# A change to a kernel

A Trainium2 kernel in Tile for eight cores. Each change is traced through the code before it is run; then its result is given, and at the end why.

## The kernel

This version passes the check below.

~~~python
import math
import concourse.bass as bass
from concourse import mybir
ALL = ("core_a", "core_b", "hbm")
F32 = mybir.dt.float32
F16 = mybir.dt.float16
BF = mybir.dt.bfloat16
I32 = mybir.dt.int32
A = mybir.ActivationFunctionType
OP = mybir.AluOpType
AX = mybir.AxisListType
ET = mybir.EngineType
NT, E, C = 4, 8, 128
NS = E * C
EPS = 1e-5
def input_shard_spec():
    return {
        "x": (ALL, None, None),
        "ctx_1024": (ALL, None, None),
        "L0_ffn_w1": (ALL, None, None),
        "L0_ffn_w2": (ALL, None, None),
        "L0_ffn_ln_g": (ALL, None),
        "L0_ffn_ln_b": (ALL, None),
        "L0_ffn_b1": (ALL, None),
        "L1_ffn_w1": (ALL, None, None),
        "L1_ffn_w2": (ALL, None, None),
        "L1_ffn_b1": (ALL, None),
    }
def kernel(tc, ins, outs):
    nc = tc.nc
    v, s, g, pe = nc.vector, nc.scalar, nc.gpsimd, nc.tensor
    out = outs[0]
    with (
        tc.sbuf_pool(name="c", bufs=1) as cp,
        tc.sbuf_pool(name="w", bufs=3) as wp,
        tc.psum_pool(name="pm", bufs=2) as pm,
        tc.psum_pool(name="ph", bufs=3) as ph,
        tc.psum_pool(name="py", bufs=2) as py,
        tc.psum_pool(name="pacc", bufs=1) as pacc,
    ):
        def ct(shape, dt, name):
            return cp.tile(shape, dt, name=name)
        def bank(name):
            return pm.tile([128, 512], F32, name=name, tag="pm")
        def bank2(name):
            return ph.tile([128, 512], F32, name=name, tag="pp")
        tok = lambda ap: ap.rearrange("b s d -> (b s) d").rearrange("(T p j) d -> p T j d", p=128, j=2)
        xb = ct([128, NT, 128], BF, "xb")
        cb = ct([128, NT, 128], BF, "cb")
        w1n = ct([128, 4, 128], BF, "w1n")
        w2n = ct([128, 512], BF, "w2n")
        wqkv = ct([128, 6, 128], BF, "wqkv")
        cols = ct([128, 8], BF, "cols")
        gt = ct([128, 4], BF, "gt")
        gc = ct([128, 4], F32, "gc")
        Mx = ct([128, 128], BF, "Mx")
        bvb = ct([128, 2, 128], BF, "bvb")
        b1r = ct([1, 2, 512], BF, "b1r")
        cen = ct([8, 128], BF, "cen")
        wgr = ct([16, 128], BF, "wgr")
        wg = ct([8, 16], BF, "wg")
        b2b = ct([128, 2, E, 128], BF, "b2b")
        w1o = ct([128, 512], BF, "w1o")
        mine = ct([128, 2, 1024], BF, "mine")
        ident = ct([128, 128], BF, "ident")
        ones = ct([128, 128], BF, "ones")
        U = ct([128, 128], BF, "U")
        Cm = ct([128, 128], BF, "Cm")
        identh = ct([128, 128], F16, "identh")
        iotah = ct([128, NS], F16, "iotah")
        sli = ct([128, E], I32, "sli")
        slot = ct([128, E], F32, "slot")
        fi = ct([128, E], F32, "fi")
        rev = ct([128, NT, E], F32, "rev")
        ec = ct([128, NT, E], BF, "ec")
        eps1 = ct([128, 1], F32, "eps1")
        eps2 = ct([128, 1], F32, "eps2")
        one = ct([128, 1], F32, "one")
        negm = ct([128, 128], BF, "negm")
        posm = ct([128, 128], BF, "posm")
        lnsc = ct([128, 1], F32, "lnsc")
        glb = ct([128, 2], F32, "glb")
        gcol = ct([128, 1], F32, "gcol")
        tg = ct([128, 4], F32, "tg")
        every = ct([128, 2, E, 1024], BF, "every")
        GT = ct([128, 2, 128], BF, "GT")
        u = ct([128, 2], BF, "u")
        wvT = ct([128, 2, 128], BF, "wvT")
        V = ct([128, 2, 4, 128], BF, "V")
        cT = ct([128, 2, 4, 64], BF, "cT")
        Kt = ct([128, 2, 2, 4, 64], BF, "Kt")
        UC = ct([128, 2, 2, 64], F32, "UC")
        gw = ct([128, 2, 2, E], BF, "gw")
        order = tc.manual_schedule(engines={ET.PE, ET.DVE, ET.Activation, ET.Pool, ET.SP})
        order.__enter__()
        nc.sync.dma_start(out=xb[:].rearrange("p (T j) d -> p T j d", j=2), in_=tok(ins["x"][:, :, :]))
        nc.scalar.dma_start(out=wqkv[:, 0, :], in_=ins["L0_xattn_Wq"][:, :])
        nc.sync.dma_start(out=wqkv[:, 1, :], in_=ins["L0_xattn_Wk"][:, :])
        nc.scalar.dma_start(out=cb[:].rearrange("p (T j) d -> p T j d", j=2), in_=tok(ins["ctx_1024"][:, :, :]))
        s.preload_act_table_set("natural_log_exp_and_others")
        nc.sync.dma_start(out=w1n[:], in_=ins["L0_ffn_w1"][0, :, :].rearrange("(p c) d -> p c d", c=4))
        nc.sync.dma_start(out=w2n[:], in_=ins["L0_ffn_w2"][0, :, :])
        nc.sync.dma_start(out=cols[:, 2:3], in_=ins["L0_ffn_ln_g"][:, :].rearrange("o d -> d o"))
        nc.sync.dma_start(out=wqkv[:, 2, :], in_=ins["L0_xattn_Wv"][:, :])
        nc.sync.dma_start(out=bvb[:, 0, :], in_=ins["L0_xattn_bv"][:].partition_broadcast(128))
        nc.sync.dma_start(out=cen[:], in_=ins["L0_ffn_centroids"][:, :])
        nc.sync.dma_start(out=wg[:], in_=ins["L1_ffn_wg"][:, :])
        nc.sync.dma_start(out=wgr[:], in_=ins["L1_ffn_wg_red"][:, :])
        nc.sync.dma_start(out=b2b[:, 0, :, :], in_=ins["L0_ffn_b2"][:, :].partition_broadcast(128))
        nc.sync.dma_start(out=wqkv[:, 3, :], in_=ins["L1_xattn_Wq"][:, :])
        nc.sync.dma_start(out=wqkv[:, 4, :], in_=ins["L1_xattn_Wk"][:, :])
        nc.sync.dma_start(out=wqkv[:, 5, :], in_=ins["L1_xattn_Wv"][:, :])
        nc.sync.dma_start(out=cols[:, 1:2], in_=ins["L1_xattn_bq"][:].unsqueeze(1))
        nc.sync.dma_start(out=bvb[:, 1, :], in_=ins["L1_xattn_bv"][:].partition_broadcast(128))
        nc.sync.dma_start(out=w1o[:], in_=ins["L1_ffn_w1"][0, :, :])
        nc.sync.dma_start(out=mine[:, 1, 512:1024], in_=ins["L1_ffn_w2"][0, :, :].rearrange("(p c) d -> p (c d)", c=4))
        nc.sync.dma_start(out=b1r[:, 1, :], in_=ins["L1_ffn_b1"][:, :])
        nc.sync.dma_start(out=b2b[:, 1, :, :], in_=ins["L1_ffn_b2"][:, :].partition_broadcast(128))
        v.memset(ones[:], 1.0)
        v.memset(eps1[:], EPS)
        v.memset(eps2[:], EPS * EPS)
        v.memset(one[:], 1.0)
        v.memset(lnsc[:], -0.5 * math.log(128.0))
        v.memset(negm[:], -1.0 / 128)
        v.memset(posm[:], 1.0 / 128)
        g.affine_select(out=ident[:], in_=ones[:], compare_op=OP.is_equal, fill=0.0, base=0, pattern=[[-1, 128]], channel_multiplier=1)
        g.dma_start(out=cols[:, 0:1], in_=ins["L0_xattn_bq"][:].unsqueeze(1))
        g.dma_start(out=cols[:, 3:4], in_=ins["L0_ffn_ln_b"][:, :].rearrange("o d -> d o"))
        g.dma_start(out=b1r[:, 0, :], in_=ins["L0_ffn_b1"][:, :])
        g.dma_start(out=gt[:, 0:2], in_=ins["g_xattn"][:].partition_broadcast(128))
        g.dma_start(out=gt[:, 2:4], in_=ins["g_ffn"][:].partition_broadcast(128))
        g.tensor_scalar(Cm[:], ident[:], -1.0 / 128, None, OP.add)
        g.tensor_tensor(glb[:, 0:1], cols[:, 3:4], cols[:, 2:3], OP.subtract)
        g.tensor_scalar(glb[:, 0:1], glb[:, 0:1], 1.0 / 128, None, OP.mult)
        g.tensor_copy(gcol[:], cols[:, 2:3])
        g.tensor_scalar(Mx[:], ident[:], gcol[:], glb[:, 0:1], OP.mult, OP.add)
        g.tensor_scalar(gc[:], gt[:], 15.0, -15.0, OP.min, OP.max)
        g.affine_select(out=U[:], in_=ones[:], compare_op=OP.is_gt, fill=0.0, base=0, pattern=[[1, 128]], channel_multiplier=-1)
        g.iota(iotah[:], pattern=[[1, NS]], base=0, channel_multiplier=0, allow_small_or_imprecise_dtypes=True)
        def bank3(name):
            return py.tile([128, 512], F32, name=name, tag="py")
        def transposes(src, mk=None):
            pb = (mk or bank)("pm_t")[:].bitcast(BF)[:, 0:len(src) * 128].rearrange("p (a b) -> p a b", b=128)
            for i, a in enumerate(src):
                pe.transpose(pb[:, i, :], a, ident[:])
            return pb
        def halves(ap):
            return ap.rearrange("p (T j) d -> p j T d", j=2)
        def stats(st, mv, x, ts):
            for t in ts:
                v.bn_stats(st[:, t, :], x[:, t, :])
            for t in ts:
                v.bn_aggr(mv[:, t, :], st[:, t, :])
        def rsq(dst, src, mul, eps, bias=0.0):
            s.activation(dst, src, A.Ln, scale=mul, bias=eps)
            s.activation(dst, dst, A.Exp, scale=-0.5, bias=bias)
        def attn_weights_pe(l, mk):
            pg = mk("pm_g")
            pe.matmul(pg[:, 0:128], lhsT=wqkv[:, 3 * l + 1, :], rhs=wqkv[:, 3 * l, :], start=True, stop=True)
            pe.matmul(pg[:, 128:129], lhsT=wqkv[:, 3 * l + 1, :], rhs=cols[:, l:l + 1], start=True, stop=True)
            return pg
        def attn_weights(l, pg):
            gm = ct([128, 1], F32, f"gm{l}")
            v.reduce_sum(gm[:], pg[:, 0:128], axis=AX.X)
            v.tensor_scalar(gm[:], gm[:], -1.0 / 128, None, OP.mult)
            v.tensor_scalar(GT[:, l, :], pg[:, 0:128], gm[:], None, OP.add)
            v.tensor_copy(u[:, l:l + 1], pg[:, 128:129])
        def key_bias(l, mk, scale):
            pu = mk("pm_u")
            for T in range(2):
                for w in range(4):
                    pe.matmul(pu[32 * w:32 * w + 32, T * 64:T * 64 + 64], lhsT=u[:, l:l + 1].to_broadcast([128, 32]), rhs=cT[:, T, w, :], start=True, stop=True)
            s.activation(UC[:, l, :, :].rearrange("p T k -> p (T k)"), pu[:, 0:128], A.Identity, scale=scale)
        def values_t(l, mk):
            return transposes([wqkv[:, 3 * l + 2, :]], mk)
        def values(l, mk):
            pv = mk("pm_v")
            pe.matmul(pv[:].rearrange("p (w d) -> p w d", w=4), lhsT=posm[:], rhs=bvb[:, l, :].unsqueeze(1).to_broadcast([128, 4, 128]), start=True, stop=False, skip_group_check=True)
            for T in range(2):
                for w in range(4):
                    pe.matmul(pv[64 * T:64 * T + 64, w * 128:(w + 1) * 128], lhsT=cT[:, T, w, :], rhs=wvT[:, l, :], start=False, stop=True, skip_group_check=True)
            return pv
        def values_copy(l, pv):
            s.activation(V[:, l, :, :].rearrange("p q d -> p (q d)"), pv[:], A.Identity, scale=tg[:, l:l + 1])
        def scores(l, xT, j, mk):
            S = mk("pm_S")[:, 0:128].rearrange("p (T k) -> p T k", T=2)
            for T in range(2):
                for w in range(4):
                    pe.matmul(S[32 * w:32 * w + 32, T, :], lhsT=xT[:, j, T, 32 * w:32 * w + 32], rhs=Kt[:, l, T, w, :], start=True, stop=True)
            return S
        def nothing():
            pass
        def warm(n):
            heat = pacc.tile([128, 512], F32, name="heat", tag="acc")
            for _ in range(n):
                pe.matmul(heat[:, 0:128], lhsT=ident[:], rhs=ident[:], start=True, stop=True)
        def attend(l, x, S, r, name, fills):
            nm = ct([128, 2, 2], F32, name + "nm")
            Sd = ct([128, 2, 2, 64], F32, name + "Sd")
            Ex = ct([128, 2, 2, 64], BF, name + "E")
            sm = ct([128, 2, 2], F32, name + "sm")
            ETr = ct([128, 2, 128], BF, name + "ET")
            x2 = ct([128, NT, 128], BF, name + "x")
            for j in range(2):
                for T in range(2):
                    t = 2 * T + j
                    v.scalar_tensor_tensor(Sd[:, j, T, :], S[j][:, T, :], r[:, t:t + 1], UC[:, l, T, :], OP.mult, OP.add)
                v.reduce_max(nm[:, j, :], Sd[:, j, :, :], axis=AX.X, negate=True)
            for j in range(2):
                for T in range(2):
                    s.activation(Ex[:, j, T, :], Sd[:, j, T, :], A.Exp, bias=nm[:, j, T:T + 1])
                fills[j]()
                pt = transposes([Ex[:, j, :, :].rearrange("p a b -> p (a b)")])
                fills[2 + j]()
                v.reduce_sum(sm[:, j, :], Ex[:, j, :, :], axis=AX.X)
                if j == 1:
                    v.reciprocal(sm[:], sm[:])
                v.tensor_copy(ETr[:, j, :], pt[:, 0, :])
            warm(2)
            for j in range(2):
                pOs = [(bank3 if j == 0 else bank2)("pO") for _ in range(2)]
                for T in range(2):
                    for w in range(4):
                        pe.matmul(pOs[T][32 * w:32 * w + 32, 0:128],
                                  lhsT=ETr[64 * T:64 * T + 64, j, 32 * w:32 * w + 32],
                                  rhs=V[64 * T:64 * T + 64, l, w, :], start=True, stop=True,
                                  tile_position=(64 * T, 32 * w))
                for T in range(2):
                    t = 2 * T + j
                    v.scalar_tensor_tensor(x2[:, t, :], pOs[T][:, 0:128], sm[:, j, T:T + 1], x[:, t, :], OP.mult, OP.add)
            warm(5)
            return x2
        def turn_half(xT, x_, j, mk):
            pt = transposes([x_[:, 2 * T + j, :] for T in range(2)], mk)
            s.copy(xT[:, j, :, :], pt)
        def share(l):
            with tc.collective(replica_groups=[list(range(8))], shared_outs=[every[:, l, :, :]], sems=1) as cc:
                (recv,) = cc.sems
                cc.remote_dma_broadcast_einops(every[:, l, :, :], mine[:, l, :], remote_sem=recv, repeat="R p f -> S p R f")
                cc.wait_inc(recv, 16, acquire=[every[:, l, :, :]])
        def split_gate(l, pu):
            v.tensor_copy(gw[:, l, 0, :], pu)
            v.tensor_tensor(gw[:, l, 1, :], pu, gw[:, l, 0, :], OP.subtract)
        def logits(l, xT):
            plg = bank("pm_lg")
            warm(3)
            for j in range(2):
                for T in range(2):
                    t = 2 * T + j
                    for i in range(2):
                        pe.matmul(plg[:, t * 8:t * 8 + 8], lhsT=xT[:, j, T, :], rhs=gw[:, l, i, :], start=(i == 0), stop=(i == 1))
            return plg[:, 0:32].rearrange("p (t e) -> p t e", e=8)
        def route(lg, name, after=(nothing, nothing)):
            mx = ct([128, NT], F32, name + "mx")
            v.reduce_max(mx[:], lg, axis=AX.X)
            d = ct([128, NT, E], F32, name + "d")
            v.tensor_tensor(d[:], lg, mx[:].unsqueeze(2).to_broadcast([128, NT, E]), OP.subtract)
            after[0]()
            eq = ct([128, NT, E], F32, name + "eq")
            v.scalar_tensor_tensor(eq[:], d[:], 0.0, rev[:], OP.is_equal, OP.mult)
            m2 = ct([128, NT], F32, name + "m2")
            v.reduce_max(m2[:], eq[:], axis=AX.X)
            after[1]()
            warm(12)
            oh = ct([128, NT, E], BF, name + "oh")
            v.tensor_tensor(oh[:], eq[:], m2[:].unsqueeze(2).to_broadcast([128, NT, E]), OP.is_equal)
            pr = bank("pm_r")
            R = pr[:, 0:32].rearrange("p (t e) -> p t e", e=E)
            pe.matmul(R, lhsT=ones[:], rhs=ec[:], start=True, stop=False, skip_group_check=True)
            pe.matmul(R, lhsT=U[:], rhs=oh[:], start=False, stop=False, skip_group_check=True)
            for t in range(NT - 1):
                pe.matmul(R[:, t + 1:NT, :], lhsT=ones[:], rhs=oh[:, t, :].unsqueeze(1).to_broadcast([128, NT - 1 - t, E]), start=False, stop=(t == 2), skip_group_check=True)
            g1 = ct([128, NT, E], F32, name + "g1")
            v.tensor_tensor(g1[:], R, oh[:], OP.mult)
            pos = ct([128, NT], F32, name + "pos")
            v.reduce_sum(pos[:], g1[:], axis=AX.X)
            return d, mx, oh, pos
        def ffn(l, xh, pos, name, func, fills):
            P = ct([128, NT, NS], BF, name + "P")
            xs = ct([128, NS], BF, name + "xs")
            posh = ct([128, NT], F16, name + "posh")
            prow = ct([128, 512], F16, name + "prow")
            PT = ct([128, E, 512], BF, name + "PT")
            ysb = ct([128, E, 128], BF, name + "y")
            def place(e):
                v.tensor_scalar(PT[:, e, :], prow[:], slot[:, e:e + 1], None, OP.is_equal)
            warm(6)
            v.tensor_copy(posh[:], pos[:])
            pp = bank3("pm_p")
            for t in range(NT):
                pe.matmul(pp[:, t * 128:(t + 1) * 128], lhsT=posh[:, t:t + 1].to_broadcast([128, 128]), rhs=identh[:], start=True, stop=True)
            s.copy(prow[:], pp[:])
            px = [bank2("px") for _ in range(2)]
            for t in range(NT):
                v.tensor_scalar(P[:, t, :], iotah[:], pos[:, t:t + 1], None, OP.is_equal)
                for i in range(2):
                    pe.matmul(px[i][:], lhsT=xh[:, t, :], rhs=P[:, t, i * 512:i * 512 + 512], start=(t == 0), stop=(t == 3))
            fills.get("gather", nothing)()
            for e in range(2):
                place(e)
            for i in range(2):
                s.activation(xs[:, i * 256:i * 256 + 256], px[0][:, i * 256:i * 256 + 256], A.Identity, bias=one[:])
            v.tensor_scalar(xs[:, 512:1024], px[1][:], 1.0, None, OP.add)
            place(2)
            place(3)
            acc = pacc.tile([128, 512], F32, name="acc", tag="acc")
            W = every[:, l, :, :]
            hs, ys = {}, {}
            def hidden(e):
                hp = ph.tile([128, 4, 128], F32, name="pp", tag="pp")
                for c in range(4):
                    pe.matmul(hp[:, c, :], lhsT=W[:, e, c * 128:(c + 1) * 128], rhs=xs[:, e * C:(e + 1) * C], start=True, stop=True)
                hs[e] = wp.tile([128, 4, 128], BF, name="h", tag="h")
                s.activation(hs[e][:], hp[:], func)
            def down(e):
                q = e // 2
                if e % 2 == 0:
                    ys[q] = bank3("y")
                for c in range(4):
                    pe.matmul(ys[q][:, (e % 2) * 128:(e % 2) * 128 + 128], lhsT=hs[e][:, c, :], rhs=W[:, e, 512 + c * 128:512 + (c + 1) * 128], start=(c == 0), stop=(c == 3))
                if e % 2 == 1:
                    v.tensor_tensor(ysb[:, 2 * q:2 * q + 2, :], ys[q][:, 0:256].rearrange("p (a d) -> p a d", a=2), b2b[:, l, 2 * q:2 * q + 2, :], OP.add)
            def scatter(q):
                for t in (0, 2, 1, 3):
                    for e in (2 * q, 2 * q + 1):
                        pe.matmul(acc[:, t * 128:(t + 1) * 128], lhsT=PT[:, e, t * 128:(t + 1) * 128], rhs=ysb[:, e, :], start=(e == 0 and t == 0), stop=(e == 7), skip_group_check=True)
            hidden(0)
            hidden(1)
            hidden(2)
            for e in range(E):
                if e < 4:
                    place(4 + e)
                down(e)
                if e + 3 < E:
                    hidden(e + 3)
                fills.get(e, nothing)()
                if e in (3, 5):
                    scatter(e // 2 - 1)
            scatter(2)
            fills.get("last", nothing)()
            scatter(3)
            return acc
        def normalised(x, mv, r, name):
            nb = ct([128, NT], F32, name + "nb")
            xh = ct([128, NT, 128], BF, name + "xh")
            def go():
                v.scalar_tensor_tensor(nb[:], mv[:, :, 0], -1.0, r[:], OP.mult, OP.mult)
                for t in range(NT):
                    s.activation(xh[:, t, :], x[:, t, :], A.Identity, scale=r[:, t:t + 1], bias=nb[:, t:t + 1])
            return xh, go
        st = ct([128, NT, 6], F32, "st")
        mv0 = ct([128, NT, 2], F32, "mv0")
        for t in range(NT):
            v.bn_stats(st[:, t, :], xb[:, t, :])
        x0T = ct([128, 2, 2, 128], BF, "x0T")
        turn_half(x0T, xb, 0, bank)
        turn_half(x0T, xb, 1, bank)
        pg = attn_weights_pe(0, bank2)
        attn_weights(0, pg)
        for t in range(NT):
            v.bn_aggr(mv0[:, t, :], st[:, t, :])
        pts = [transposes([cb[:, 2 * T + j, :] for j in range(2)], mk) for T, mk in ((0, bank3), (1, bank2))]
        for T in range(2):
            (s.copy if T else v.tensor_copy)(cT[:, T, :, :].rearrange("p w (j i) -> p j w i", j=2), pts[T].rearrange("p j (w i) -> p j w i", w=4))
        r0 = ct([128, NT], F32, "r0")
        rsq(r0[:], mv0[:, :, 1], 1.0, eps1[:], lnsc[:])
        pt1 = transposes([w1n[:, c, :] for c in range(4)], bank)
        for T, mk in ((0, bank3), (1, bank2)):
            pk = mk("pm_k")
            pe.matmul(pk[:, 0:256], lhsT=GT[:, 0, :], rhs=cT[:, T, :, :].rearrange("p w k -> p (w k)"), start=True, stop=True)
            (s.copy if T else v.tensor_copy)(Kt[:, 0, T, :, :].rearrange("p w k -> p (w k)"), pk[:, 0:256])
        key_bias(0, bank2, 128 ** -0.5)
        ptv = values_t(0, bank2)
        S = [scores(0, x0T, j, mk) for j, mk in ((0, bank3), (1, bank))]
        s.copy(wvT[:, 0, :], ptv[:, 0, :])
        w1raw = ct([128, 512], BF, "w1raw")
        w2v = w2n[:].rearrange("p (f c) -> p c f", c=4)
        cenT = ct([128, 8], BF, "cenT")
        s.copy(w1raw[:], pt1.rearrange("p c f -> p (c f)"))
        pv = values(0, bank2)
        pt2 = transposes([w2v[:, c, :] for c in range(4)], bank2)
        pc1 = bank3("pm_c")
        pe.transpose(pc1[:].bitcast(BF)[:, 0:8], cen[:], ident[0:8, 0:8])
        L = {}
        def fill00():
            s.activation(tg[:], gc[:], A.Exp, scale=2.0)
            s.activation(tg[:], tg[:], A.Ln, bias=one[:])
            s.activation(tg[:], tg[:], A.Exp, scale=-1.0)
            s.activation(tg[:], tg[:], A.Identity, scale=-2.0, bias=one[:])
            values_copy(0, pv)
        def fill02():
            v.tensor_copy(cenT[:], pc1[:].bitcast(BF)[:, 0:8])
            pd = bank3("pm_d")
            pe.matmul(pd[:], lhsT=Mx[:], rhs=w1raw[:], start=True, stop=False)
            pe.matmul(pd[:].rearrange("p (c f) -> p c f", c=4), lhsT=posm[0:1, :], rhs=b1r[:, 0, :].rearrange("o (f c) -> o c f", c=4), start=False, stop=True)
            L["pd"] = pd
        def fill01():
            s.copy(mine[:, 0, 512:1024].rearrange("p (c f) -> p c f", c=4), pt2)
            s.copy(mine[:, 0, 0:512], L["pd"][:])
        def fill03():
            pc2 = bank("pm_c")
            pe.matmul(pc2[:, 0:8], lhsT=Cm[:], rhs=cenT[:], start=True, stop=True)
            split_gate(0, pc2[:, 0:8])
        x1 = x1b = attend(0, xb, S, r0, "a0", (fill00, fill01, fill02, fill03))
        g.iota(sli[:], pattern=[[C, E]], base=0, channel_multiplier=1)
        g.tensor_copy(slot[:], sli[:])
        g.tensor_copy(fi[:], iotah[:, 0:E])
        g.tensor_scalar(rev[:], fi[:].unsqueeze(1).to_broadcast([128, NT, E]), -1.0, 8.0, OP.mult, OP.add)
        g.tensor_copy(ec[:], fi[:].unsqueeze(1).to_broadcast([128, NT, E]))
        g.tensor_copy(identh[:], ident[:])
        wgf = ct([8, 16], F32, "wgf")
        sq = ct([8, 16], F32, "sq")
        nrm = ct([8, 1], F32, "nrm")
        wgu = ct([8, 16], BF, "wgu")
        wguT = ct([16, 8], BF, "wguT")
        gu = ct([128, 2, 8], BF, "gu")
        g.tensor_copy(wgf[:], wg[:])
        g.tensor_tensor(sq[:], wgf[:], wgf[:], OP.mult)
        share(0)
        x1T = ct([128, 2, 2, 128], BF, "x1T")
        turn_half(x1T, x1b, 0, bank)
        turn_half(x1T, x1b, 1, bank)
        mv = ct([128, NT, 2], F32, "f0mv")
        stats(st, mv, x1, (0, 2, 1, 3))
        r1 = ct([128, NT], F32, "f0r1")
        r2 = ct([128, NT], F32, "f0r2")
        lg = logits(0, x1T)
        rsq(r2[:], mv[:, :, 1], 1.0 + EPS, eps2[:])
        xh, norm = normalised(x1, mv, r2, "f0")
        def wg_norm():
            v.reduce_sum(nrm[:], sq[:], axis=AX.X)
        d, mx, oh, pos = route(lg, "f0", (norm, wg_norm))
        rsq(r1[:], mv[:, :, 1], 1.0, eps1[:])
        al = ct([128, NT], F32, "al")
        r1g = ct([128, NT], F32, "r1g")
        base = ct([128, NT, 128], F32, "base")
        mvf0 = mv
        def gather_fill():
            L["pd"] = bank("pm_d")
            pe.matmul(L["pd"][:], lhsT=negm[:], rhs=w1o[:], start=True, stop=False)
            pe.matmul(L["pd"][:], lhsT=posm[0:1, :], rhs=b1r[:, 1, :], start=False, stop=True)
            L["pg"] = attn_weights_pe(1, bank)
            v.tensor_scalar(r1g[:], r1[:], tg[:, 2:3], None, OP.mult)
            v.tensor_tensor(al[:], mx[:], r1[:], OP.mult)
            for t in range(NT):
                g.tensor_scalar(base[:, t, :], x1[:, t, :], mvf0[:, t, 0:1], r1g[:, t:t + 1], OP.subtract, OP.mult)
            g.tensor_tensor(base[:], base[:], x1[:], OP.add)
            s.activation(al[:], al[:], A.Exp, scale=-1.0)
            v.tensor_scalar(nrm[:], nrm[:], 1e-8, None, OP.max)
            s.activation(nrm[:], nrm[:], A.Ln)
            s.activation(nrm[:], nrm[:], A.Exp, scale=-0.5)
        def f0():
            v.tensor_scalar(wgu[:], wgf[:], nrm[:], None, OP.mult)
            v.tensor_scalar(al[:], al[:], 1.0, None, OP.add)
        def f1():
            pd1 = L["pd"]
            v.tensor_tensor(mine[:, 1, 0:512].rearrange("p (c f) -> p c f", c=4), w1o[:].rearrange("p (f c) -> p c f", c=4), pd1[:].rearrange("p (f c) -> p c f", c=4), OP.add)
        def f3():
            attn_weights(1, L["pg"])
            L["pc"] = bank("pm_c")
            pe.transpose(L["pc"][:].bitcast(BF)[0:16, 0:8], wgu[:], ident[0:8, 0:8])
            v.tensor_copy(wguT[:], L["pc"][:].bitcast(BF)[0:16, 0:8])
        def f5():
            L["pu"] = bank("pm_c")
            pe.matmul(L["pu"][:, 0:8], lhsT=wgr[:], rhs=wguT[:], start=True, stop=True)
            v.tensor_copy(gu[:, 0, :], L["pu"][:, 0:8])
            v.tensor_tensor(gu[:, 1, :], L["pu"][:, 0:8], gu[:, 0, :], OP.subtract)
            v.reciprocal(al[:], al[:])
            v.tensor_scalar(al[:], al[:], tg[:, 2:3], None, OP.mult)
        def last():
            pk = bank("pm_k")
            pe.matmul(pk[:], lhsT=GT[:, 1, :], rhs=cT[:].rearrange("p T w k -> p (T w k)"), start=True, stop=True)
            s.copy(Kt[:, 1, :, :, :].rearrange("p T w k -> p (T w k)"), pk[:])
            key_bias(1, bank2, 1.0)
            ptv = values_t(1, bank2)
            s.copy(wvT[:, 1, :], ptv[:, 0, :])
        acc = ffn(0, xh, pos, "f0", A.Relu, {"gather": gather_fill, 0: f0, 1: f1, 3: f3, 5: f5, "last": last})
        pu = bank("pm_c")
        for i in range(2):
            pe.matmul(pu[:, 0:8], lhsT=Cm[:], rhs=gu[:, i, :], start=(i == 0), stop=(i == 1))
        split_gate(1, pu[:, 0:8])
        share(1)
        pv1 = values(1, bank2)
        x2 = ct([128, NT, 128], BF, "x2")
        x2b = x2
        x2T = ct([128, 2, 2, 128], BF, "x2T")
        mv = ct([128, NT, 2], F32, "a1mv")
        ra = ct([128, NT], F32, "a1r")
        tj = lambda ap, j: ap.rearrange("p (T j) -> p j T", j=2)[:, j, :]
        S = []
        for j in range(2):
            for T in range(2):
                t = 2 * T + j
                v.scalar_tensor_tensor(x2[:, t, :], acc[:, t * 128:(t + 1) * 128], al[:, t:t + 1], base[:, t, :], OP.mult, OP.add)
            if j == 0:
                values_copy(1, pv1)
            stats(st, mv, x2, (j, 2 + j))
            turn_half(x2T, x2b, j, bank)
            rsq(tj(ra[:], j), tj(mv[:, :, 1], j), 1.0, eps1[:])
            S.append(scores(1, x2T, j, bank2))
        x3 = x3b = attend(1, x2, S, ra, "a1", (nothing, nothing, lambda: warm(4), nothing))
        x3T = ct([128, 2, 2, 128], BF, "x3T")
        turn_half(x3T, x3b, 0, bank)
        turn_half(x3T, x3b, 1, bank)
        mv = ct([128, NT, 2], F32, "f1mv")
        stats(st, mv, x3, (0, 2, 1, 3))
        r1 = ct([128, NT], F32, "f1r1")
        rsq(r1[:], mv[:, :, 1], 1.0, eps1[:])
        lg = logits(1, x3T)
        xh, norm = normalised(x3, mv, r1, "f1")
        d, mx, oh, pos = route(lg, "f1", (norm, nothing))
        sc = ct([128, NT], F32, "sc")
        ex = ct([128, NT, E], F32, "ex")
        g.tensor_tensor(ex[:], d[:], r1[:].unsqueeze(2).to_broadcast([128, NT, E]), OP.mult)
        s.activation(ex[:], ex[:], A.Exp)
        s.preload_act_table_set("gelu_and_others")
        def f0():
            v.reduce_sum(sc[:], ex[:], axis=AX.X)
        def f1():
            v.reciprocal(sc[:], sc[:])
            v.tensor_scalar(sc[:], sc[:], tg[:, 3:4], None, OP.mult)
        acc = ffn(1, xh, pos, "f1", A.Gelu, {0: f0, 1: f1})
        xo = ct([128, NT, 128], BF, "xo")
        allx = ct([128, 2, 8, 256], BF, "allx")
        ov = out[:, :, :].rearrange("b s d -> (b s) d").rearrange("(r T p j) d -> p T r j d", p=128, T=2, j=2)
        for t in range(NT):
            v.scalar_tensor_tensor(xo[:, t, :], acc[:, t * 128:(t + 1) * 128], sc[:, t:t + 1], x3[:, t, :], OP.mult, OP.add)
        with tc.collective(replica_groups=[list(range(8))], shared_outs=[allx[:]], sems=2) as cc:
            for T in range(2):
                cc.remote_dma_broadcast_einops(allx[:, T, :, :], xo[:, 2 * T:2 * T + 2, :].rearrange("p j d -> p (j d)"), remote_sem=cc.sems[T], repeat="R p f -> S p R f")
            for T in range(2):
                cc.wait_inc(cc.sems[T], 16, acquire=[allx[:, T, :, :]])
        for T in range(2):
            for r in range(0, 8, 4):
                (nc.sync if r == 0 else nc.scalar).dma_start(out=ov[:, T, r:r + 4, :, :], in_=allx[:, T, r:r + 4, :].rearrange("p r (j d) -> p r j d", j=2))
        order.__exit__(None, None, None)
~~~

## The check

Each version is built for the chip and then run in the instruction-level simulator with its race detector on. The run must end, and the outputs must be finite and agree with the reference within bounds. A version can fail by a data race, a semaphore race, a deadlock, NaN or inf, wrong values, a read of memory that it has not written, or a refusal by the build. The simulator fills memory that was never written with NaN and refuses most reads of bytes that still belong to an earlier tile. Tile gives a tile its slot at its first write; tiles of one tag take their slots in the order in which the code first writes them, while other ready work may be reordered; a deadlock over slots is found when the kernel is built.

## Change 1, to the kernel above

~~~diff
--- before.py
+++ after.py
@@ -275,13 +275,11 @@
             pos = ct([128, NT], F32, name + "pos")
             v.reduce_sum(pos[:], g1[:], axis=AX.X)
             return d, mx, oh, pos
-        def ffn(l, xh, pos, name, func, fills):
-            P = ct([128, NT, NS], BF, name + "P")
-            xs = ct([128, NS], BF, name + "xs")
-            posh = ct([128, NT], F16, name + "posh")
-            prow = ct([128, 512], F16, name + "prow")
-            PT = ct([128, E, 512], BF, name + "PT")
-            ysb = ct([128, E, 128], BF, name + "y")
+        work = [[ct(shape, dt, f"f{l}{n}") for n, shape, dt in (
+            ("P", [128, NT, NS], BF), ("xs", [128, NS], BF), ("posh", [128, NT], F16), ("prow", [128, 512], F16),
+            ("PT", [128, E, 512], BF), ("ysb", [128, E, 128], BF))] for l in range(2)]
+        def ffn(l, xh, pos, func, fills, acc=None, first=True, final=True):
+            P, xs, posh, prow, PT, ysb = work[l]
             def place(e):
                 v.tensor_scalar(PT[:, e, :], prow[:], slot[:, e:e + 1], None, OP.is_equal)
             warm(6)
@@ -303,7 +301,8 @@
             v.tensor_scalar(xs[:, 512:1024], px[1][:], 1.0, None, OP.add)
             place(2)
             place(3)
-            acc = pacc.tile([128, 512], F32, name="acc", tag="acc")
+            if acc is None:
+                acc = pacc.tile([128, 512], F32, name="acc", tag="acc")
             W = every[:, l, :, :]
             hs, ys = {}, {}
             def hidden(e):
@@ -323,7 +322,7 @@
             def scatter(q):
                 for t in (0, 2, 1, 3):
                     for e in (2 * q, 2 * q + 1):
-                        pe.matmul(acc[:, t * 128:(t + 1) * 128], lhsT=PT[:, e, t * 128:(t + 1) * 128], rhs=ysb[:, e, :], start=(e == 0 and t == 0), stop=(e == 7), skip_group_check=True)
+                        pe.matmul(acc[:, t * 128:(t + 1) * 128], lhsT=PT[:, e, t * 128:(t + 1) * 128], rhs=ysb[:, e, :], start=(first and e == 0 and t == 0), stop=(final and e == 7), skip_group_check=True)
             hidden(0)
             hidden(1)
             hidden(2)
@@ -430,6 +429,14 @@
         def wg_norm():
             v.reduce_sum(nrm[:], sq[:], axis=AX.X)
         d, mx, oh, pos = route(lg, "f0", (norm, wg_norm))
+        most = ct([1, 2], F32, "most")
+        flag = ct([1, 1], I32, "flag")
+        def count(l, oh):
+            pn = bank("pm_n")
+            for t in range(NT):
+                pe.matmul(pn[0:1, 0:8], lhsT=ones[:, 0:1], rhs=oh[:, t, :], start=(t == 0), stop=(t == 3))
+            v.reduce_max(most[:, l:l + 1], pn[0:1, 0:8], axis=AX.X)
+        keep0 = (x1, xh, pos, oh)
         rsq(r1[:], mv[:, :, 1], 1.0, eps1[:])
         al = ct([128, NT], F32, "al")
         r1g = ct([128, NT], F32, "r1g")
@@ -467,6 +474,7 @@
             v.tensor_tensor(gu[:, 1, :], L["pu"][:, 0:8], gu[:, 0, :], OP.subtract)
             v.reciprocal(al[:], al[:])
             v.tensor_scalar(al[:], al[:], tg[:, 2:3], None, OP.mult)
+            count(0, keep0[3])
         def last():
             pk = bank("pm_k")
             pe.matmul(pk[:], lhsT=GT[:, 1, :], rhs=cT[:].rearrange("p T w k -> p (T w k)"), start=True, stop=True)
@@ -474,7 +482,7 @@
             key_bias(1, bank2, 1.0)
             ptv = values_t(1, bank2)
             s.copy(wvT[:, 1, :], ptv[:, 0, :])
-        acc = ffn(0, xh, pos, "f0", A.Relu, {"gather": gather_fill, 0: f0, 1: f1, 3: f3, 5: f5, "last": last})
+        acc = ffn(0, xh, pos, A.Relu, {"gather": gather_fill, 0: f0, 1: f1, 3: f3, 5: f5, "last": last})
         pu = bank("pm_c")
         for i in range(2):
             pe.matmul(pu[:, 0:8], lhsT=Cm[:], rhs=gu[:, i, :], start=(i == 0), stop=(i == 1))
@@ -516,15 +524,62 @@
         s.preload_act_table_set("gelu_and_others")
         def f0():
             v.reduce_sum(sc[:], ex[:], axis=AX.X)
+            count(1, oh)
+            v.tensor_scalar(flag[:], most[:, 0:1], most[:, 1:2], float(C), OP.max, OP.is_gt)
         def f1():
             v.reciprocal(sc[:], sc[:])
             v.tensor_scalar(sc[:], sc[:], tg[:, 3:4], None, OP.mult)
-        acc = ffn(1, xh, pos, "f1", A.Gelu, {0: f0, 1: f1})
+        acc = ffn(1, xh, pos, A.Gelu, {0: f0, 1: f1})
+        full = nc.values_load(flag[0:1, 0:1], min_val=0, max_val=1, skip_runtime_bounds_check_because="result of a comparison")
         xo = ct([128, NT, 128], BF, "xo")
         allx = ct([128, 2, 8, 256], BF, "allx")
         ov = out[:, :, :].rearrange("b s d -> (b s) d").rearrange("(r T p j) d -> p T r j d", p=128, T=2, j=2)
         for t in range(NT):
             v.scalar_tensor_tensor(xo[:, t, :], acc[:, t * 128:(t + 1) * 128], sc[:, t:t + 1], x3[:, t, :], OP.mult, OP.add)
+        def rounds(l, xh, pos, oh, func, name):
+            oe = ct([128, NT, E], F32, name + "oe")
+            rank = ct([128, NT], F32, name + "rank")
+            ok = ct([128, NT], F32, name + "ok")
+            pr = ct([128, NT], F32, name + "pr")
+            v.tensor_tensor(oe[:], oh[:], ec[:], OP.mult)
+            v.reduce_sum(rank[:], oe[:], axis=AX.X)
+            v.scalar_tensor_tensor(rank[:], rank[:], float(-C), pos[:], OP.mult, OP.add)
+            acc = pacc.tile([128, 512], F32, name="acc", tag="acc")
+            for k in range(4):
+                v.tensor_scalar(ok[:], rank[:], float(C * k), None, OP.is_ge)
+                v.scalar_tensor_tensor(ok[:], rank[:], float(C * k + C), ok[:], OP.is_lt, OP.mult)
+                v.tensor_scalar(pr[:], pos[:], float(1 - C * k), None, OP.add)
+                v.tensor_tensor(pr[:], pr[:], ok[:], OP.mult)
+                v.tensor_scalar(pr[:], pr[:], -1.0, None, OP.add)
+                ffn(l, xh, pr, func, {}, acc, k == 0, k == 3)
+            return acc
+        order.__exit__(None, None, None)
+        with tc.If(full > 0):
+            x1, xh, pos, oh = keep0
+            acc = rounds(0, xh, pos, oh, A.Relu, "s0")
+            for t in range(NT):
+                v.scalar_tensor_tensor(x2[:, t, :], acc[:, t * 128:(t + 1) * 128], al[:, t:t + 1], base[:, t, :], OP.mult, OP.add)
+            stats(st, mv, x2, range(NT))
+            rsq(ra[:], mv[:, :, 1], 1.0, eps1[:])
+            for j in range(2):
+                turn_half(x2T, x2, j, bank)
+            S = [scores(1, x2T, j, mk) for j, mk in ((0, bank), (1, bank3))]
+            x3s = attend(1, x2, S, ra, "s1", (nothing,) * 4)
+            for j in range(2):
+                turn_half(x3T, x3s, j, bank)
+            stats(st, mv, x3s, range(NT))
+            rsq(r1[:], mv[:, :, 1], 1.0, eps1[:])
+            lg = logits(1, x3T)
+            xh, norm = normalised(x3s, mv, r1, "s2")
+            d, mx, oh, pos = route(lg, "s2", (norm, nothing))
+            v.tensor_tensor(ex[:], d[:], r1[:].unsqueeze(2).to_broadcast([128, NT, E]), OP.mult)
+            s.activation(ex[:], ex[:], A.Exp)
+            v.reduce_sum(sc[:], ex[:], axis=AX.X)
+            v.reciprocal(sc[:], sc[:])
+            v.tensor_scalar(sc[:], sc[:], tg[:, 3:4], None, OP.mult)
+            acc = rounds(1, xh, pos, oh, A.Gelu, "s2")
+            for t in range(NT):
+                v.scalar_tensor_tensor(xo[:, t, :], acc[:, t * 128:(t + 1) * 128], sc[:, t:t + 1], x3s[:, t, :], OP.mult, OP.add)
         with tc.collective(replica_groups=[list(range(8))], shared_outs=[allx[:]], sems=2) as cc:
             for T in range(2):
                 cc.remote_dma_broadcast_einops(allx[:, T, :, :], xo[:, 2 * T:2 * T + 2, :].rearrange("p j d -> p (j d)"), remote_sem=cc.sems[T], repeat="R p f -> S p R f")
@@ -533,4 +588,3 @@
         for T in range(2):
             for r in range(0, 8, 4):
                 (nc.sync if r == 0 else nc.scalar).dma_start(out=ov[:, T, r:r + 4, :, :], in_=allx[:, T, r:r + 4, :].rearrange("p r (j d) -> p r j d", j=2))
-        order.__exit__(None, None, None)
~~~

### Trace

1. Hunks in order.
   - `work` creates P, xs, posh, prow, PT, ysb for l=0 and l=1 once, as `f0P`…`f1ysb`. `ffn` loses `name` and gains `acc`, `first`, `final`.
   - `ffn` allocates `acc` (pacc, tag "acc", bufs=1) only when none is given.
   - `scatter` masks start/stop by `first`/`final`.
   - New `most` [1,2] F32, `flag` [1,1] I32, `count` (tag "pm"), and `keep0`.
   - `f5` gains `count(0, keep0[3])`; layer-1 `f0` gains `count(1, oh)` and the flag; then `nc.values_load`.
   - `rounds` is added, `order.__exit__` moves ahead of `tc.If(full > 0)`, and the If body recomputes layer 0 to `xo`.
   - The last collective and output DMAs now lie outside the manual schedule.

2. Do the `work` tiles collide or grow? The old code made `f0P`, `f1P` and so on in two calls, with the same shapes; only "y" becomes "ysb". Neighbouring names are `f0pos`, `f0xh`, `f0nb`, none equal. The slot comes at the first write, so early tile() calls cost nothing. New If tiles: `s1Sd` 1024 B, `s1E` 512, `s1ET` 512, `s1x` 1024, `s2xh` 1024, and several of 128 B or less. The large existing ones are `every` 32768, two P 16384, two PT 16384, `allx` 8192. The growth of about 5 KiB leaves SBUF far from its roughly 208 KiB.

3. Is `acc` in the ordinary path unchanged? `ffn(0, ...)` and `ffn(1, ...)` pass no acc, with first=final=True. `warm(6)` writes `heat` first, and `acc` first gets written in `scatter(0)`, as before. The start flag is again `e == 0 and t == 0`. The main path is the same instruction stream here.

4. `count(0, keep0[3])` in `f5`. Tag "pm" has two slots. `pd` was read in `f1`, `pg` in `f3`, `pc` in `f3`, and `pu` is read by the two DVE lines before the count. So `pm_n` takes the slot that `pc` freed. Four matmuls have lhsT [128,1] BF and rhs [128,8] BF and output [1,8] on partition 0, start at t=0, stop at t=3. `v.reduce_max(most[:, l:l + 1], pn[0:1, 0:8])` has one PSUM input and an SBUF output, both legal for VectorE. The next pm tiles are `pm_k` (needs `pu` freed) and then `pm_c` (needs `pm_n` freed by that reduce_max). Every reader precedes the next writer in the fixed order, so no cycle arises.

5. `count(1, oh)` in layer 1: which `oh` does the closure see? `f0` runs inside `ffn(1, ...)`, before the If reassigns `oh`; it holds layer 1's one-hot. `keep0` holds layer 0's tuple, built before the rebind. By then `pm_lg` has been read by `d` and `mx`, `pm_r` by `g1`; a slot is free.

6. `flag`: `v.tensor_scalar(flag[:], most[:, 0:1], most[:, 1:2], float(C), OP.max, OP.is_gt)`. Column 0 was written in `f5`, column 1 on the line before. The pointer scalar is F32 [1,1], the immediate is 128.0, and the output is I32 0 or 1. Does the back-to-back read need a wait? The Trainium skill's VectorE page warns that a following instruction may read a `[P,1]` statistic stale; Tile records this read-after-write and generates the semaphore.

7. `values_load` follows `ffn(1, ...)` in the manual order. Each engine waits for `flag`, which DVE produces during e=0, before DVE's own load. Nothing DVE needs for `flag` lies after a load on another engine: the count matmuls are earlier in PE's order. How the load is lowered is not printed.

8. The If body must build whether it is taken or not. Suspicion: `rounds` holds one `acc` over four `ffn` calls, and each begins with `warm(6)`, which asks tag "acc" for a tile with bufs=1. k=0: `heat` is written before `acc`, so it takes the slot, is released, and `acc` gets it at `scatter(0)`. k=1: a new `heat` needs the slot, while `acc` stays live until `x2` (or `xo`) reads it after k=3. In fixed PE order that would be a cycle: heat waits for acc's release, and the k=1 scatters stand behind heat.

9. Does that order hold? `order.__exit__(None, None, None)` stands before `with tc.If(full > 0):`, so these instructions go to the scheduler. The heat matmuls read only `ident`, and nothing reads `heat`. The scatters of k=1..3 write an `acc` that already has its slot, so they are not first writes and do not queue behind heat by tag order. They may be issued while heat stays pending. After the `x2` reads, `acc` is freed and the three heats run, then `attend`'s heats. Layer 1 repeats this, with its last three heats after the `xo` reads. No later write needed before the release belongs to tag "acc". So no cycle is forced; it remains the construct most exposed to a build deadlock.

10. Other tags in the If. "pp": px[0], px[1], then eight hp per round; each is read by an activation or an add. "py": pm_p, then four y, each read by the add; `S[1]` is read into Sd before the two pO are needed. "pm": `S[0]`, the Ex transposes and turns all have readers independent of later pm tiles. "h" has three slots and down(e) frees each. None holds a slot across rounds.

11. Names and values in the If: `mv` is `f1mv`, `r1` is `f1r1`, `st`, `ra`, `x2T`, `x3T`, `ex`, `sc`, `base`, `al`, `tg` were all written earlier. `stats(..., range(NT))` iterates a range twice, which is allowed. `ones.T @ ec` in `route` gives 128e, and in `rounds` rank = pos − 128e. Round k=0 gives pr = pos or −1, and k=3 gives pos − 384 or −1; −1 matches neither `iotah` nor `slot`. The start flag is set only at k=0, so rounds sum in `acc`, provided its PE writes keep code order under the scheduler.

12. Is the branch taken? Each core has 512 tokens over 8 experts, mean 64, limit 128. In the passing kernel a rank ≥ 128 would run into the next expert's slots and give wrong values, so the drawn inputs most likely stay at or below 128 and `full` is 0. Then `xo` from the ordinary path stands.

13. Could cores taking different branches break the collective? It lies after the If, so every core reaches it. Its waits are unchanged: 16 per `cc.sems[T]`, acquiring `allx[:, T]`, and the output DMAs read `allx` after that acquire under tracked dependences. It reads `xo`, whose writers, unconditional and conditional, precede it.

14. Activation tables: the If uses Ln and Exp after the gelu preload; the Trainium skill's ScalarE page says a load is normally placed before an activation that needs one. After the If no ACTIVATE remains.

15. Weighing: the ordinary path gains only small legal instructions. The riskiest new access is `heat` at k≥1 against the live `acc`; it is closed by the exit of the manual schedule ahead of the If, since the scatters can pass the pending heats. The forecast is a pass, with a slot deadlock at build as the main alternative.

Verdict before the run: it passes the check (chance of passing: 64 in 100).

### Result

The version passed the check.

## Why change 1 passed

A near version deadlocked:

~~~text
concourse.bass_interp.DeadlockException: Deadlock detected!
Tile pm_n_578 (needed by I-579, InstMatmult from kernel.py::437) is waiting for a slot of tag 'pm' of pool 'pm' (bufs=2); all of that tag's slots are held by pm_d_519, pm_g_522.
If the tiles on a line above must be live at the same time, raise bufs= for their tag or give some of them another tag.
Core 0, ins I-580, InstMatmult from kernel.py::437 deadlocked waiting for instruction I-579, InstMatmult from kernel.py::437 to start in instruction I-580
Core 0, ins I-581, InstMatmult from kernel.py::437 deadlocked waiting for instruction I-580, InstMatmult from kernel.py::437 to start in instruction I-581
[cut]
~~~

From that version to this one:

~~~diff
--- before.py
+++ after.py
@@ -458,5 +458,4 @@
             s.activation(nrm[:], nrm[:], A.Exp, scale=-0.5)
         def f0():
-            count(0, keep0[3])
             v.tensor_scalar(wgu[:], wgf[:], nrm[:], None, OP.mult)
             v.tensor_scalar(al[:], al[:], 1.0, None, OP.add)
@@ -476,4 +475,5 @@
             v.reciprocal(al[:], al[:])
             v.tensor_scalar(al[:], al[:], tg[:, 2:3], None, OP.mult)
+            count(0, keep0[3])
         def last():
             pk = bank("pm_k")
~~~

The place that could most easily break is the "pm" slot that `count` takes for `pm_n`; the tag has `bufs=2`. `gather_fill` opens `L["pd"] = bank("pm_d")` and `L["pg"]`. Their readers come late: `pd1` in `f1`, and `attn_weights(1, L["pg"])` in `f3`.

The near version called `count(0, keep0[3])` in `f0`, before either reader. Its message names exactly that: `pm_n_578` waits while all slots are held by `pm_d_519, pm_g_522`. The `v.reduce_max` of that count needs the matmul I-579, and in VectorE's fixed order it stands ahead of both readers, so neither slot can be freed. That was found at build, so that version was never run.

In the passing version the call stands last in `f5`. By then `pd` and `pg` have been read, and `pc` was consumed by `v.tensor_copy(wguT[:], ...)` in `f3`, so a slot is free for `pm_n`. `pu` was read by the two `gu` lines just before. `v.reduce_max(most[:, l:l + 1], ...)` then frees `pm_n`.

The rule comes from the message and the stated slot behaviour: under a fixed order, a tile's first write must follow the last reads of enough earlier tiles of its tag where those reads stand behind work that needs the write. Inside the `If`, `heat` against the live `acc` did not deadlock at build; that `order.__exit__(None, None, None)` standing first is what prevents it is inferred from the code, since no run without it is shown. Whether the arm executed is not shown.

On a chip. No chip run of this version is shown, and a pass in the simulator leaves that open.

The trace in hindsight. The forecast was right. Step 4 decided it: it listed the readers of `pd`, `pg`, `pc` and `pu` and found a free "pm" slot at `f5`, which the near version's `f0` lacked. Step 15 ranked `heat` against `acc` as the riskier place; the pass settles that doubt for the build, as step 9 argued. Step 12 rested on a guess about the drawn inputs, and step 7 on the unprinted lowering of `values_load`. Step 11's condition on write order in `acc` stays open if the arm did not run; its values are then not run.

To carry over. When a helper that allocates from a small PSUM tag is inserted into a manually ordered kernel, list which tiles of that tag are still unread at the call. Where their last readers would stand behind the call's own instructions in the fixed order, and that order is kept, the call must come after enough of those readers, or `bufs=` must be raised or the new tile given another tag.
